# A change to a kernel

A Trainium2 kernel in raw Bass. Each change is traced through the code before it is run; then its result is given, and at the end why.

## The inputs

From the reference program:

~~~python
kernel_name = 'mk_prb_d1_jaxref_r4_c99b77'
~~~

The reference program's inputs, by name, type and shape:

~~~text
L0_attn_hidden_states: float32 [4, 2048, 256]
L0_attn_Wq: float32 [256, 256]
L0_attn_bq: float32 [256]
L0_attn_Wk: float32 [256, 256]
L0_attn_bk: float32 [256]
L0_attn_Wv: float32 [256, 256]
L0_attn_bv: float32 [256]
L0_attn_Wo: float32 [256, 256]
L0_attn_bo: float32 [256]
L0_ffn_wg: float32 [256, 16]
L0_ffn_bg: float32 [16]
L0_ffn_w1: float32 [16, 256, 64]
L0_ffn_b1: float32 [16, 64]
L0_ffn_w2: float32 [16, 64, 256]
L0_ffn_b2: float32 [16, 256]
L0_ffn_gamma: float32 [256]
L0_ffn_beta: float32 [256]
~~~

## The kernel

This version passes the check below. Parts that the changes do not touch are left out, as marked.

~~~python
from contextlib import ExitStack
import concourse.bass as bass
from concourse import mybir
from concourse.alu_op_type import AluOpType as ALU
F32 = mybir.dt.float32
BF16 = mybir.dt.bfloat16
I32 = mybir.dt.int32
F32R = mybir.dt.float32r
RING = 4
ACT = mybir.ActivationFunctionType
AX = mybir.AxisListType
ds = bass.ds
P = 128
B, S, D = 4, 2048, 256
H = 16
HD = D // H
E, F = 16, 64
TOPK_TOKENS = S // 2
TOKENS = B * S
TILES = TOKENS // P
BLK = 512
TPB = BLK // P
NBLK = TOKENS // BLK
BPS = S // BLK
ST = S // P
KC = D // P
EP = E // 2
HEADS = B * H
# ... lines 29 to 38 stand in the diff
        self.eng, self.sem, self.base, self.n = eng, sem, base, 0
    def __call__(self, ins):
        self.n += 1
        ins.then_inc(self.sem, 1)
        self.eng.wait_ge(self.sem, self.base + self.n)
def wait_apart(eng, sem, value, passed):
    eng.wait_ge(sem, value)
    eng.sem_inc(passed, 1)
def build(nc, x, wqT, wkT, wvT, woT, bq, bk, bv, bo, wg, bg, w1, b1, w2, b2, gamma, beta, out):
    top = ExitStack()
    with top:
        def sb(name, shape, dt=F32, ctx=top):
            return ctx.enter_context(nc.sbuf_tensor(name, shape, dt))
        def ps(name, shape, ctx):
# ... lines 53 to 60 stand in the diff
        passed = [sem(f"passed_{e}") for e in ("dve", "pe", "pool")]
        x_blocks = x.rearrange("(n t p) d -> n p t d", p=P, t=TPB)
        out_blocks = out.rearrange("(n t p) d -> n p t d", p=P, t=TPB)
        tok_all = sb("tok_all", [P, NBLK, KC * BLK])
        v_all = sb("v_all", [P, B, H, ST, HD])
        ident = sb("ident", [P, P])
        warm = sb("warm", [P, 1])
        early = ExitStack()
        with early:
            b2_rows = sb("b2_rows", [PARTS * E, D], BF16, ctx=early)
            b1_col = sb("b1_col", [P, EP], ctx=early)
# ... lines 72 to 92 left out
        num_ring = [sb("num0", [P, KC, BLK])]
        inv_ring = [sb("inv0", [H * PARTS, BLK], BF16)]
        inv_parts = sb("inv_parts", [P, PARTS, BLK], BF16)
        spread = sb("spread", [H * PARTS, D], BF16)
# ... lines 97 to 104 left out
def norm(nc, sem, sb, ps, t):
# ... lines 106 to 140 left out
    with nc.Block() as block:
# ... lines 142 to 153 left out
        def _(dve):
# ... lines 155 to 192 left out
            with dve.Fori(0, (NBLK - 4) // 2) as i:
                for k in range(2):
                    turn = i * 2 + 1 + k
# ... lines 196 to 206 left out
        def _(pool):
# ... lines 208 to 210 left out
            pool.affine_select(out=t["ident"][:, :], in_=t["ident"][:, :], compare_op=ALU.not_equal,
                               fill=1.0, base=0, pattern=[[-1, P]], channel_multiplier=1).then_inc(ident_made, 1)
            pool.sem_inc(rstd_done, 2)
            with pool.Fori(0, NBLK // 2) as i:
                for u in range(2):
                    blk = i * 2 + u
                    wait_apart(pool, mv_done, blk + 1, t["passed"][2])
                    pool.tensor_scalar(var[u][:, :], mv[u][:, :, 1], EPS_LN, None, ALU.add).then_inc(pool_chain, 1)
# ... lines 219 to 228 left out
            pool.tensor_tensor(b2_parts[:, 2, :], b2_left[:, :], b2_parts[:, 1, :], ALU.subtract).then_inc(b2_split, 1)
        @block.scalar
        def _(act):
            for loads, landed in ((now, now_in), (later, later_in)):
                for dst, src in loads:
                    act.dma_start(dst, src).then_inc(landed, 16)
            act.wait_ge(ident_made, 1)
            act.activation(t["warm"][:, :], t["ident"][:, 0:1], ACT.Copy)
            act.sem_inc(ps_freed, 2)
            with act.Fori(0, NBLK // 2) as i:
                for u in range(2):
                    blk = i * 2 + u
                    for c in range(KC):
# ... lines 242 to 244 left out
                        act.activation(xT[u][:, c, :], xT_ps[c][:, :], ACT.Copy).then_inc(xT_copied, 1)
                        act.activation(tok_all[:, ds(blk, 1), c * BLK:(c + 1) * BLK].rearrange("p n s -> p (n s)"),
                                       xT_ps[c][:, :], ACT.Copy).then_inc(ps_freed, 1)
        @block.tensor
        def _(pe):
            pe.sem_inc(transposed, 2)
            pe.sem_inc(projected, 2 * TPB)
            def transpose(blk, u):
                pe.wait_ge(xn_done, blk + 3)
                for c in range(KC):
                    pe.wait_ge(ps_freed, blk * 2 + c + 1)
                    for k in range(TPB):
                        ins = pe.transpose(xT_ps[c][:, k * P:(k + 1) * P], xn[u][:, k, c * P:(c + 1) * P], t["ident"][:, :])
                    ins.then_inc(transposed, 1)
            def project_tokens(blk, u):
                pe.wait_ge(xT_copied, blk * 2 + 2)
                for k in range(TPB):
# ... lines 262 to 264 left out
                    for c in range(KC):
                        ins = pe.matmul(vg_ps[:, k, 0:D + E], xT[u][:, c, k * P:(k + 1) * P], t["wvg_sb"][:, c, :],
                                        start=(c == 0), stop=(c == KC - 1))
                    ins.then_inc(projected, 1)
# ... lines 269 to 271 left out
            with pe.Fori(0, NBLK // 2 - 1) as i:
                for k in range(2):
                    transpose(i * 2 + k + 1, 1 - k)
                    project_tokens(i * 2 + k, k)
            transpose(NBLK - 1, 1)
            project_tokens(NBLK - 2, 0)
            project_tokens(NBLK - 1, 1)
# ... lines 279 to 286 stand in the diff
    biases = [t["bqs_col"], t["bqs_col"], t["bk_col"], t["bk_col"]]
# ... lines 288 to 298 stand in the diff
    masked, mask_stored = sem("p_masked"), sem("p_mask_stored")
    chain = sem("p_chain")
    loop_chain = sem("p_loop_chain")
    lg = t["logits"]
    work = sb("work", [P, 4, TILES, E])
# ... lines 304 to 306 left out
    order = sb("order", [P, E])
    denom = sb("denom", [P, ST, E])
    gt = sb("gt", [B * E, S])
# ... lines 310 to 313 left out
    TOP = 30
    power = sb("power", [B * E, TOP + 1])
    bits = sb("bits", [B * E, TOP + 1], I32)
    power_i = sb("power_i", [B * E, TOP + 1], I32)
    cand = sb("cand", [B * E, 1], I32)
    drop = sb("drop", [B * E, 1], I32)
    count = sb("count", [B * E, 1])
    need = sb("need", [B * E, 1])
    ordered = sem("p_ordered")
    with nc.Block() as block:
        @block.tensor
        def _(pe):
# ... lines 326 to 332 stand in the diff
                                            t["tok_all"][:, ds(blk, 1), c * BLK:(c + 1) * BLK].rearrange("p n s -> p (n s)"),
                                            start=(c == 0), stop=(c == KC - 1))
                        ins.then_inc(scored, 1)
            chunks(0, NBLK // 4)
            pe.wait_ge(routed, 1)
            for s in range(ST):
                ins = pe.transpose(route_ps[:, s * P:(s + 1) * P], tmp[:, s * B:(s + 1) * B, :].rearrange("p b e -> p (b e)"),
                                   t["ident"][:, :])
            ins.then_inc(route_t, 1)
# ... lines 342 to 397 stand in the diff
                sp.sem_inc(stored[m], 16)
# ... lines 399 to 412 stand in the diff
        def _(dve):
            do = Chain(dve, chain)
            wide = lambda a: a[:, :].unsqueeze(2).broadcast_to([P, TILES, E])
            do(dve.tensor_reduce(red[:, :], lg[:, :, :], AX.X, ALU.max))
            dve.tensor_tensor(lg[:, :, :], lg[:, :, :], wide(red), ALU.subtract).then_inc(shifted, 1)
            dve.wait_ge(exped, 1)
            do(dve.tensor_reduce(red[:, :], ex[:, :, :], AX.X, ALU.add))
            do(dve.reciprocal(red[:, :], red[:, :]))
            do(dve.tensor_tensor(ex[:, :, :], ex[:, :, :], wide(red), ALU.mult))
# ... lines 422 to 459 left out
            STEP, UNROLL = 3, 3
            UPPER = TOP - 15
            for begin, weights in ((0, upper), (UPPER, route_ps[:, :])):
                with dve.Fori(begin // UNROLL, (begin + UPPER) // UNROLL) as i:
                    step = Chain(dve, loop_chain, i * (STEP * UNROLL))
                    for j in range(UNROLL):
                        try_bit(step, i * UNROLL + j, weights)
            try_bit(do, TOP, route_ps[:, :], last=True)
            bound = cand[:, :].bitcast(F32)
            do(dve.tensor_scalar(gt[:, :], route_ps[:, :], bound, None, ALU.is_gt, ALU.add, accum_out=count[:, :]))
            do(dve.tensor_scalar(need[:, :], count[:, :], -1.0, float(TOPK_TOKENS), ALU.mult, ALU.add))
            do(dve.tensor_scalar(eq[:, :], route_ps[:, :], bound, None, ALU.is_equal))
            do(dve.tensor_tensor_scan(cum[:, :], eq[:, :], eq[:, :], 0.0, ALU.add, ALU.max))
# ... lines 473 to 489 stand in the diff
    w1_lo = sb("w1_lo", [P, KC, E * F], F32R)
    w2_hi = sb("w2_hi", [P, EP, D], F32R)
    w2_lo = sb("w2_lo", [P, EP, D], F32R)
    mask_bc = [sb(f"mask_bc{q}", [P, QTR, BLK], BF16) for q in range(2)]
    mask_rows = sb("mask_rows", [PARTS * E, BLK], BF16)
# ... lines 495 to 514 left out
    pieces = [*([(w1_raw[q], w1_hi[:, :, w1_cols[q]], w1_lo[:, :, w1_cols[q]])] for q in range(4)),
              [(g[k][:, :], *(flat(w)[:, k * BLK:(k + 1) * BLK] for w in (w2_hi, w2_lo))) for k in range(2)],
              [(flat(z), *(flat(w)[:, 2 * BLK:4 * BLK] for w in (w2_hi, w2_lo)))]]
    piece_in = [sem(f"e_piece_in{k}") for k in range(len(pieces))]
# ... lines 519 to 525 left out
    rounded = sem("e_rounded")
    split = sem("e_split")
# ... lines 528 to 536 left out
    with nc.Block() as block:
        @block.sync
        def _(sp):
            def masks(blk, q):
                for k in range(2):
                    src = t["mask_b"].rearrange("(b e k) s -> b k e s", b=B, k=2)[
                        ds(blk // BPS, 1), k, q * QTR:(q + 1) * QTR, ds((blk % BPS) * BLK, BLK)]
                    sp.dma_start(mask_bc[q % 2][k * F:(k + 1) * F, :, :],
                                 src.broadcast_to([F, QTR, BLK])).then_inc(masks_in[q % 2], 16)
            def tokens(blk):
                src = t["mask_b"][ds((blk // BPS) * E, E), ds((blk % BPS) * BLK, BLK)]
                sp.dma_start(mask_rows[:, :], src.unsqueeze(0).broadcast_to([PARTS, E, BLK])).then_inc(loaded, 16)
                sp.dma_start(x_in[:, :, :], t["x_blocks"][ds(blk, 1)].rearrange("n p t d -> (n p) t d")).then_inc(loaded, 16)
# ... lines 550 to 561 left out
            def step(blk, following=True):
                for q in range(4):
                    if q < 2 or following:
                        sp.wait_ge(gated, blk * EP + (q + 1) * QTR)
                        masks(blk + q // 2, (q + 2) % 4)
                    if q == 1 and not (isinstance(blk, int) and blk == 0):
                        sp.wait_ge(based, blk + 2)
                        tokens(blk)
# ... lines 570 to 574 left out
        def _(pe):
            pe.sem_inc(used, 2)
            def hide(blk, u, e):
# ... lines 578 to 582 left out
                pair = slice(e * P, (e + 1) * P)
# ... lines 584 to 651 left out
        def _(dve):
# ... lines 653 to 659 left out
            def renormalise(blk):
                dve.wait_ge(loaded, (blk + 1) * 32)
                for k in range(TPB):
                    st = stats[:, ds(blk * TPB + k, 1), :].rearrange("p n s -> p (n s)")
                    ins = dve.tensor_scalar(z[:, k, :], x_in[:, k, :], st[:, 0:1], st[:, 1:2], ALU.subtract, ALU.mult)
# ... lines 665 to 672 left out
            def statistics(blk):
                dve.wait_ge(z_done, blk * TPB + 2 * TPB)
                for k in range(TPB):
                    ins = dve.bn_stats(bn[:, k, :], z[:, k, :])
                ins.then_inc(bn_done, 1)
                wait_apart(dve, bn_done, blk + 1, t["passed"][0])
                for k in range(TPB):
                    ins = dve.bn_aggr(mv[:, k, :], bn[:, k, :])
                ins.then_inc(mv_done, 1)
            def scale(blk):
                dve.wait_ge(rstd_done, blk + 1)
                for k in range(TPB):
                    ins = dve.tensor_scalar(z[:, k, :], z[:, k, :], mv[:, k, 0:1], rstd[:, k:k + 1], ALU.subtract, ALU.mult)
                ins.then_inc(normed, 1)
            def times_gamma(blk):
                dve.wait_ge(normed, blk + 1)
                dve.tensor_tensor(z[:, :, :], z[:, :, :], t["gamma_bc"][:, :].unsqueeze(1).broadcast_to([P, TPB, D]),
                                  ALU.mult).then_inc(scaled, 1)
            def split_xn(blk, u):
                dve.wait_ge(xn_rounded, blk + 1)
                dve.tensor_tensor(xn_lo[u][:, :], xn(blk), xn_hi[u][:, :].bitcast(F32), ALU.subtract).then_inc(xn_split, 1)
# ... lines 694 to 708 left out
            for k, piece in enumerate(pieces):
                dve.wait_ge(piece_rounded, k + 1)
                for src, hi, lo in piece:
                    ins = dve.tensor_tensor(lo, src, hi.bitcast(F32), ALU.subtract)
                ins.then_inc(piece_split, 1)
# ... lines 714 to 724 left out
        def _(pool):
            pool.sem_inc(based, 2)
            def split_units(blk, e):
                n = blk * EP + e
                pool.wait_ge(rounded, n + 1)
                pool.tensor_tensor(g_lo[e % 2][:, :], g[e % 2][:, :], g_hi[e % 2][:, :].bitcast(F32), ALU.subtract).then_inc(split, 1)
# ... lines 731 to 735 left out
            def finish(blk):
                pool.wait_ge(shifted, blk + 1)
                pool.wait_ge(scaled, blk + 1)
                pool.tensor_tensor(tok_all[:, ds(blk, 1), :].rearrange("p n (k d) -> p (n k) d", k=TPB),
                                   z[:, :, :], x_in[:, :, :], ALU.add).then_inc(based, 1)
            def block_step(blk, last=True):
                for e in range(EP):
                    split_units(blk, e)
                    if last and e == AHEAD - 1:
                        invert(blk - 1)
                    if last and e == AHEAD + 1:
                        finish(blk - 1)
            block_step(0, last=False)
            with pool.Fori(1, NBLK) as blk:
                block_step(blk)
            invert(NBLK - 1)
# ... lines 752 to 782 stand in the diff
    exped = sem("a_exped")
# ... lines 784 to 1020 stand in the diff
                    dve.wait_ge(piece, n * PAIRS + p + 1)
                    if p == 0 and not (isinstance(n, int) and n < R):
# ... lines 1023 to 1029 stand in the diff
                for r in range(R):
                    maxima(i * R + r, r)
            maxima(HEADS - 1, (HEADS - 1) % R)
            dve.wait_ge(sums_in, 16)
            invert_sums(dve, t, sums, sem_inv_chain, sums_inverted)
def sum_rows(t, half):
    return t["att_dram"].rearrange("n (j r) s -> (n j) r s", r=VW)[half * P:(half + 1) * P, HD, :]
def invert_sums(dve, t, sums, chain_sem, done):
    chain, parts = Chain(dve, chain_sem), t["inv_parts"]
    chain(dve.reciprocal(sums[:, :], sums[:, :]))
# ... lines 1040 to 1042 left out
    dve.tensor_copy(parts[:, PARTS - 1, :], sums[:, :]).then_inc(done, 1)
def load_block(eng, t, blk, u):
# ... lines 1045 to 1047 left out
    for c in range(KC):
        heads = ds((blk // BPS) * H + c * (H // KC), H // KC)
        eng.dma_start(t["num_ring"][u][:, c, :], sums_at[heads, j, 0:HD, :].rearrange("n j r s -> (n j) r s")).then_inc(t["out_loaded"][u], 16)
    eng.dma_start(t["inv_ring"][u][:, :], inverses[ds((blk // BPS) * H, H), j].rearrange("n j k s -> (n j) k s")).then_inc(t["out_loaded"][u], 16)
def output(nc, sem, sb, ps, t):
# ... lines 1053 to 1057 left out
    rounded, split = sem("o_rounded"), sem("o_split")
    num, inv, loaded = t["num_ring"], t["inv_ring"], t["out_loaded"]
    LOADS = KC + 1
    first = lambda u: 16 if u == 0 else 0
    sums = sb("sums2", [P, BLK])
    sums_in, sums_inverted, inv_chain = sem("o_sums_in"), sem("o_sums_inverted"), sem("o_inv_chain")
# ... lines 1064 to 1066 left out
    stored = [sem(f"o_stored{u}") for u in range(2)]
# ... lines 1068 to 1071 left out
    with nc.Block() as block:
        @block.sync
        def _(sp):
            sp.dma_start(sums[:, :], sum_rows(t, 1)).then_inc(sums_in, 16)
            for blk in range(1, RING):
                load_block(sp, t, blk, blk)
            sp.wait_ge(sums_inverted, 1)
            sp.dma_start(t["inverse_dram"][P:2 * P], t["inv_parts"][:, :, :]).then_inc(sums_in, 16)
            def reload(i):
                for u in range(RING):
                    sp.wait_ge(split, (i - 1) * RING + u + 1)
# ... lines 1083 to 1086 left out
            sp.wait_ge(sums_in, 32)
# ... lines 1088 to 1090 left out
        def _(dve):
# ... lines 1092 to 1096 left out
            def add(i, u):
# ... lines 1098 to 1118 left out
        def _(pe):
            def hand_out(i, u):
                pe.wait_ge(loaded[u], (i + 1) * 16 * LOADS + first(u))
                pe.wait_ge(divided, i * RING + u + 1)
                for c in range(KC):
                    ins = pe.matmul(inv_ps[u % 2][:, c, :], t["spread"][:, c * P:(c + 1) * P], inv[u][:, :], start=True, stop=True)
# ... lines 1125 to 1169 left out
            def store(i, u):
                blk = i * RING + u
                act.wait_ge(added, blk * 2 + 6)
                act.dma_start(t["out_blocks"][ds(blk, 1)].rearrange("n p t d -> (n p) t d"), res[u % 2][:, :, :]).then_inc(stored[u % 2], 16)
# ... lines 1174 to 1210 left out
~~~

## The check

Each version is built for the chip and then run in the instruction-level simulator with its race detector on. The run must end, and the outputs must be finite and agree with the reference within bounds. A version can fail by a data race, a semaphore race, a deadlock, NaN or inf, wrong values, a read of memory that it has not written, or a refusal by the build. The simulator fills memory that was never written with NaN and refuses most reads of bytes that still belong to an earlier tile.

## Change 1, to the kernel above

~~~diff
--- before.py
+++ after.py
@@ -29,10 +29,9 @@
 EPS_LN, EPS_GATE = 1e-5, 1e-6
 SCALE = float(HD) ** -0.5
 PARTS = 3
-Q_ORDER = [(0, 3), (1, 2), (2, 1)]
-K_ORDER = [(0, 3), (0, 2), (0, 1)]
-FEAT = 6 * HD
-SHIFT = PARTS
+FEAT = 3 * HD
+LOWER, UPPER = 0, 64
+SHIFT = 2
 VW = 32
 class Chain:
     def __init__(self, eng, sem, base=0):
@@ -53,8 +52,8 @@
             return ctx.enter_context(nc.psum_tensor(name, shape, F32))
         def sem(name):
             return top.enter_context(nc.semaphore(name))
-        q_parts = nc.dram_tensor("q_parts", [PARTS, B * D, S], BF16).ap()
-        k_parts = nc.dram_tensor("k_parts", [PARTS, B * D, S], BF16).ap()
+        q_parts = nc.dram_tensor("q_parts", [2, B * D, S], F32).ap()
+        k_parts = nc.dram_tensor("k_parts", [2, B * D, S], F32).ap()
         att_dram = nc.dram_tensor("att_dram", [HEADS, P, BLK], F32).ap()
         mask_b = nc.dram_tensor("mask_b", [B * E, S], BF16).ap()
         inverse_dram = nc.dram_tensor("inverse_dram", [HEADS * BPS, PARTS, BLK], BF16).ap()
@@ -279,8 +278,7 @@
 def project(nc, sem, sb, ps, t):
     M = 2 * KC
     f32s = [sb(f"f32s{m}", [P, BLK]) for m in range(M)]
-    rest = [sb(f"rest{m}", [P, BLK]) for m in range(M)]
-    parts = [sb(f"parts{m}", [P, PARTS, BLK], BF16) for m in range(M)]
+    parts = [sb(f"parts{m}", [P, 2, BLK], F32R) for m in range(M)]
     qk_ps = [ps(f"qk_ps{m}", [P, BLK]) for m in range(M)]
     route_ps = ps("route_ps", [B * E, S])
     weights = [t["wqT_sb"], t["wqT_sb"], t["wkT_sb"], t["wkT_sb"]]
@@ -288,11 +286,8 @@
     scales = [SCALE, SCALE, 1.0, 1.0]
     targets = [t["q_parts"], t["q_parts"], t["k_parts"], t["k_parts"]]
     scored = sem("p_scored")
-    first = sem("p_first")
-    rest_done = sem("p_rest")
-    second = sem("p_second")
-    third = sem("p_third")
-    rest_last, third_last = sem("p_rest_last"), sem("p_third_last")
+    rounded = sem("p_rounded")
+    split = sem("p_split")
     stored = [sem(f"p_stored{m}") for m in range(M)]
     shifted, exped = sem("p_shifted"), sem("p_exped")
     routed, route_t = sem("p_routed"), sem("p_route_t")
@@ -326,7 +321,7 @@
             def chunks(lo, hi):
                 with pe.Fori(lo, hi) as blk:
                     for m in range(M):
-                        pe.wait_ge(first, blk * M + m + 1)
+                        pe.wait_ge(rounded, blk * M + m + 1)
                         for c in range(KC):
                             half = m % KC
                             ins = pe.matmul(qk_ps[m][:, :], weights[m][:, c, half * P:(half + 1) * P],
@@ -342,56 +337,29 @@
             chunks(NBLK // 4, NBLK)
         @block.scalar
         def _(act):
-            act.sem_inc(first, M)
+            act.sem_inc(rounded, M)
             act.wait_ge(shifted, 1)
             act.activation(ex[:, :, :], lg[:, :, :], ACT.Exp).then_inc(exped, 1)
-            def take_first(n, m, blk):
-                act.wait_ge(scored, n + 1)
-                act.wait_ge(rest_done, n + 1)
-                act.activation(f32s[m][:, :], qk_ps[m][:, :], ACT.Identity, bias=biases[m][:, m % KC:m % KC + 1], scale=scales[m])
-                act.wait_ge(stored[m], blk * 16 + 16)
-                act.activation(parts[m][:, 0, :], qk_ps[m][:, :], ACT.Identity, bias=biases[m][:, m % KC:m % KC + 1],
-                               scale=scales[m]).then_inc(first, 1)
-            def take_second(n, m):
-                act.wait_ge(rest_done, n + 1 + M)
-                act.activation(parts[m][:, 1, :], rest[m][:, :], ACT.Copy).then_inc(second, 1)
-            take_first(0, 0, 0)
-            with act.Fori(0, NBLK - 1) as blk:
+            with act.Fori(0, NBLK) as blk:
                 for m in range(M):
-                    take_first(blk * M + m + 1, (m + 1) % M, blk + (m + 1) // M)
-                    take_second(blk * M + m, m)
-            last = (NBLK - 1) * M
-            for m in range(M):
-                if m + 1 < M:
-                    take_first(last + m + 1, m + 1, NBLK - 1)
-                act.wait_ge(rest_last, m + 1)
-                act.activation(parts[m][:, 1, :], rest[m][:, :], ACT.Copy).then_inc(second, 1)
+                    act.wait_ge(scored, blk * M + m + 1)
+                    act.wait_ge(split, blk * M + m + 1)
+                    act.activation(f32s[m][:, :], qk_ps[m][:, :], ACT.Identity, bias=biases[m][:, m % KC:m % KC + 1], scale=scales[m])
+                    act.wait_ge(stored[m], blk * 16 + 16)
+                    act.activation(parts[m][:, 0, :], qk_ps[m][:, :], ACT.Identity, bias=biases[m][:, m % KC:m % KC + 1],
+                                   scale=scales[m]).then_inc(rounded, 1)
             act.wait_ge(masked, 1)
             act.dma_start(t["mask_b"], mask16).then_inc(mask_stored, 16)
             act.wait_ge(mask_stored, 16)
         @block.gpsimd
         def _(pool):
-            pool.sem_inc(rest_done, M)
-            pool.sem_inc(third, M)
+            pool.sem_inc(split, M)
             pool.iota(order_i[:, :], pattern=[[-1, E]], base=E, channel_multiplier=0)
             pool.iota(power_i[:, :], pattern=[[-1, TOP + 1]], base=127 + TOP, channel_multiplier=0).then_inc(ordered, 1)
-            def take_rest(n, m):
-                pool.wait_ge(first, n + 1 + M)
-                pool.wait_ge(third, n + 1)
-                pool.tensor_tensor(rest[m][:, :], f32s[m][:, :], parts[m][:, 0, :], ALU.subtract).then_inc(rest_done, 1)
-            def take_third(n, m):
-                pool.wait_ge(second, n + 1)
-                pool.tensor_tensor(parts[m][:, 2, :], rest[m][:, :], parts[m][:, 1, :], ALU.subtract).then_inc(third, 1)
-            take_rest(0, 0)
-            with pool.Fori(0, NBLK - 2) as blk:
+            with pool.Fori(0, NBLK) as blk:
                 for m in range(M):
-                    take_rest(blk * M + m + 1, (m + 1) % M)
-                    take_third(blk * M + m, m)
-            last = (NBLK - 2) * M
-            for m in range(M):
-                if m + 1 < M:
-                    take_rest(last + m + 1, m + 1)
-                take_third(last + m, m)
+                    pool.wait_ge(rounded, blk * M + m + 1 + M)
+                    pool.tensor_tensor(parts[m][:, 1, :], f32s[m][:, :], parts[m][:, 0, :].bitcast(F32), ALU.subtract).then_inc(split, 1)
         @block.sync
         def _(sp):
             for m in range(M):
@@ -399,14 +367,11 @@
             def store(blk, m):
                 row = (blk // BPS) * D + (m % KC) * P
                 sp.dma_start(targets[m][:, ds(row, P), ds((blk % BPS) * BLK, BLK)].rearrange("r p s -> p r s"),
-                             parts[m][:, :, :]).then_inc(stored[m], 16)
-            with sp.Fori(0, NBLK - 1) as blk:
+                             parts[m][:, :, :].bitcast(F32)).then_inc(stored[m], 16)
+            with sp.Fori(0, NBLK) as blk:
                 for m in range(M):
-                    sp.wait_ge(third, blk * M + m + 1 + M)
+                    sp.wait_ge(split, blk * M + m + 1 + M)
                     store(blk, m)
-            for m in range(M):
-                sp.wait_ge(third_last, m + 1)
-                store(NBLK - 1, m)
             for m in range(M):
                 sp.wait_ge(stored[m], 16 * NBLK + 16)
         @block.vector
@@ -473,17 +438,6 @@
             do(dve.scalar_tensor_tensor(eq[:, :], cum[:, :], need[:, :], eq[:, :], ALU.is_le, ALU.mult))
             do(dve.tensor_tensor(gt[:, :], gt[:, :], eq[:, :], ALU.add))
             dve.tensor_copy(mask16, gt[:, :]).then_inc(masked, 1)
-            last = (NBLK - 1) * M
-            def last_third(m):
-                dve.wait_ge(second, last + m + 1)
-                dve.tensor_tensor(parts[m][:, 2, :], rest[m][:, :], parts[m][:, 1, :], ALU.subtract).then_inc(third_last, 1)
-            for m in range(M):
-                dve.wait_ge(first, last + m + 1 + M)
-                dve.wait_ge(third, last + m + 1)
-                dve.tensor_tensor(rest[m][:, :], f32s[m][:, :], parts[m][:, 0, :], ALU.subtract).then_inc(rest_last, 1)
-                if m:
-                    last_third(m - 1)
-            last_third(M - 1)
 def experts(nc, sem, sb, ps, t):
     QTR = EP // 4
     w1_hi = sb("w1_hi", [P, KC, E * F], F32R)
@@ -752,31 +706,36 @@
             finish(NBLK - 1)
 def attend(nc, sem, sb, ps, t):
     R = 3
-    q_feat = [sb(f"q_feat{r}", [FEAT + SHIFT, S], BF16) for r in range(R)]
-    k_feat = [sb(f"k_feat{r}", [FEAT + SHIFT, S], BF16) for r in range(R)]
+    U = 6
+    QB = S // BLK
+    PAIRS = ST * 2
+    EARLY = 10
+    TURN_AT, TURN_AFTER = 13, 1
+    LAG = 2
+    SLOTS = ST * QB + 1
+    LOADS = 4
+    ROUNDS = (HEADS - 4) // U
+    q_feat = [sb(f"q_feat{r}", [P, S], F32R) for r in range(2)]
+    k_feat = [sb(f"k_feat{r}", [P, S], F32R) for r in range(2)]
     prob = [sb(f"prob{r}", [P, S]) for r in range(R)]
     v_head = [sb(f"v_head{r}", [P, ST, VW]) for r in range(R)]
-    att = [sb(f"att{r}", [P, BLK]) for r in range(R)]
+    att = [sb(f"att{r}", [P, BLK]) for r in range(2)]
     half_max = [sb(f"half_max{r}", [P, ST, 2]) for r in range(R)]
     row_max = [sb(f"row_max{r}", [P, ST]) for r in range(R)]
-    left = sb("left", [P, ST])
-    minus_one = sb("minus_one", [P, ST])
-    shift = sb("shift", [P, SHIFT, ST], BF16)
-    shift_t = sb("shift_t", [SHIFT * ST, P], BF16)
-    ident16 = sb("ident16", [P, P], BF16)
+    shift = sb("shift", [P, SHIFT, ST], F32R)
+    shift_t = sb("shift_t", [SHIFT * ST, P], F32R)
     s_ps = [ps(f"s_ps{r}", [P, BLK]) for r in range(R)]
     m_ps = [ps(f"m_ps{r}", [P, 2 * BLK]) for r in range(2)]
     a_ps = ps("a_ps", [P, BLK])
-    QB = S // BLK
-    PAIRS = ST * 2
-    shift_ps = m_ps[0][:, :].bitcast(BF16)[0:SHIFT * ST, 0:P]
-    fed = [sem(f"a_fed{r}") for r in range(R)]
-    LOADS = len(Q_ORDER) + len(K_ORDER)
+    LOW, UP = slice(LOWER, LOWER + FEAT), slice(UPPER, UPPER + FEAT + SHIFT)
+    SHIFT_ROWS = slice(UPPER + FEAT, UPPER + FEAT + SHIFT)
+    fed_low = [sem(f"a_fed_low{r}") for r in range(2)]
+    fed_up = [sem(f"a_fed_up{r}") for r in range(2)]
     piece = sem("a_piece")
     maxed = sem("a_maxed")
     row_maxed = sem("a_row_maxed")
+    shift_rounded = sem("a_shift_rounded")
     shift_done = sem("a_shift")
-    shift_turned = sem("a_turned")
     shift_read = sem("a_shift_read")
     shift_in = sem("a_shift_in")
     scored = sem("a_scored")
@@ -784,237 +743,237 @@
     weighed = sem("a_weighed")
     v_ready = sem("a_v_ready")
     att_read = sem("a_att_read")
-    att_out = [sem(f"a_att_out{r}") for r in range(R)]
-    chain_sem = sem("a_chain")
+    att_out = [sem(f"a_att_out{r}") for r in range(2)]
     sums_in, sums_inverted, sem_inv_chain = sem("a_sums_in"), sem("a_sums_inverted"), sem("a_inv_chain")
-    sums = sb("sums", [P, BLK])
-    spread_f, spread_chain = sb("spread_f", [H * PARTS, D]), sem("a_spread")
-    consts, consts16, ones_made = sem("a_consts"), sem("a_consts16"), sem("a_ones_made")
-    PER = 2
-    EARLY = 5 * PER
-    AFTER = ST - 4
-    assert EARLY + (AFTER - 1) * PER == PAIRS
-    TURN_AT = AFTER + 2
-    TURN_PIECE = (TURN_AT - AFTER) * PER
-    LINKS = 4
+    sums = t["num_ring"][0][:, 0, :]
+    spread_f, spread_chain = prob[2][0:H * PARTS, 0:D], sem("a_spread")
+    ones_set, ones_made = sem("a_ones_set"), sem("a_ones_made")
+    def slot(g, kt, qb, turn=True):
+        return 1 + g * SLOTS + kt * QB + qb + (turn and (kt, qb) > (TURN_AT, TURN_AFTER))
+    def turn_slot(g):
+        return 1 + g * SLOTS + TURN_AT * QB + TURN_AFTER + 1
+    def tile(g, kt):
+        return g * ST + kt
     with nc.Block() as block:
         @block.gpsimd
         def _(pool):
+            pool.memset(prob[0][96:P, :], 1.0).then_inc(ones_set, 1)
             for r in range(R):
-                pool.memset(v_head[r][:, :, :], 1.0)
-            pool.memset(minus_one[:, :], -1.0).then_inc(consts, 1)
-            pool.wait_ge(consts, 1)
+                pool.memset(v_head[r][:, :, :], 1.0).then_inc(ones_set, 1)
+            pool.wait_ge(ones_set, 1 + R)
+            pool.memset(spread_f, 1.0).then_inc(spread_chain, 1)
+            pool.wait_ge(spread_chain, 1)
+            pool.affine_select(out=spread_f, in_=spread_f, compare_op=ALU.is_ge, fill=0.0, base=0,
+                               pattern=[[-PARTS, H], [0, HD]], channel_multiplier=1).then_inc(spread_chain, 1)
+            pool.wait_ge(spread_chain, 2)
+            pool.affine_select(out=spread_f, in_=spread_f, compare_op=ALU.is_ge, fill=0.0, base=PARTS - 1,
+                               pattern=[[PARTS, H], [0, HD]], channel_multiplier=-1).then_inc(spread_chain, 1)
+            pool.wait_ge(spread_chain, 3)
+            pool.tensor_copy(t["spread"][:, :], spread_f).then_inc(spread_chain, 1)
+            pool.wait_ge(spread_chain, 4)
             def copy_v(n, r):
                 pool.tensor_copy(v_head[r][:, :, 0:HD],
                                  t["v_all"][:, :, :, :, :].rearrange("p b h s d -> p (b h) s d")[:, ds(n, 1)].rearrange("p n s d -> p (n s) d")
                                  ).then_inc(v_ready, 1)
             def split_shift(n, r):
-                pool.wait_ge(row_maxed, n + 1)
-                if not (isinstance(n, int) and n == 0):
-                    pool.wait_ge(shift_turned, n)
-                do = Chain(pool, chain_sem, n * LINKS)
-                do(pool.tensor_tensor(shift[:, 0, :], row_max[r][:, :], minus_one[:, :], ALU.mult))
-                do(pool.tensor_tensor(left[:, :], row_max[r][:, :], shift[:, 0, :], ALU.add))
-                do(pool.tensor_tensor(shift[:, 1, :], left[:, :], minus_one[:, :], ALU.mult))
-                do(pool.tensor_tensor(left[:, :], left[:, :], shift[:, 1, :], ALU.add))
-                pool.tensor_tensor(shift[:, 2, :], left[:, :], minus_one[:, :], ALU.mult).then_inc(shift_done, 1)
-            pool.memset(spread_f[:, :], 1.0).then_inc(spread_chain, 1)
-            pool.wait_ge(spread_chain, 1)
-            pool.affine_select(out=spread_f[:, :], in_=spread_f[:, :], compare_op=ALU.is_ge, fill=0.0, base=0,
-                               pattern=[[-PARTS, H], [0, HD]], channel_multiplier=1).then_inc(spread_chain, 1)
-            pool.wait_ge(spread_chain, 2)
-            pool.affine_select(out=spread_f[:, :], in_=spread_f[:, :], compare_op=ALU.is_ge, fill=0.0, base=PARTS - 1,
-                               pattern=[[PARTS, H], [0, HD]], channel_multiplier=-1).then_inc(spread_chain, 1)
-            pool.wait_ge(spread_chain, 3)
-            pool.tensor_copy(t["spread"][:, :], spread_f[:, :]).then_inc(spread_chain, 1)
-            pool.wait_ge(spread_chain, 4)
-            for r in range(R):
-                pool.memset(k_feat[r][FEAT:FEAT + SHIFT, :], 1.0).then_inc(ones_made, 1)
-            pool.wait_ge(ones_made, R)
+                pool.wait_ge(shift_rounded, n + 1)
+                pool.tensor_tensor(shift[:, 1, :], row_max[r][:, :], shift[:, 0, :].bitcast(F32), ALU.subtract).then_inc(shift_done, 1)
             for n in range(R):
                 copy_v(n, n)
             split_shift(0, 0)
-            with pool.Fori(0, (HEADS - R - 1) // R) as i:
-                for r in range(R):
-                    n = i * R + R + r
-                    split_shift(n - R + 1, (r + 1) % R)
-                    pool.wait_ge(weighed, (n - R + 1) * ST + 3)
-                    copy_v(n, r)
-            for n in range(HEADS - 1, HEADS + R - 1):
-                split_shift(n - R + 1, (n + 1) % R)
-                if n < HEADS:
-                    pool.wait_ge(weighed, (n - R + 1) * ST + 3)
-                    copy_v(n, n % R)
+            def step(g, r, following=True, more=True):
+                if more:
+                    pool.wait_ge(weighed, tile(g, 0) + R)
+                    copy_v(g + 2, (r + 2) % R)
+                if following:
+                    split_shift(g + 1, (r + 1) % R)
+            step(0, 0, more=False)
+            with pool.Fori(0, ROUNDS) as i:
+                for r in range(1, U + 1):
+                    step(i * U + r, r)
+            for g in range(1 + ROUNDS * U, HEADS):
+                step(g, g, following=g + 1 < HEADS, more=g + 2 < HEADS)
         @block.sync
         def _(sp):
-            def feed(n, r):
-                for parts, feat, order in ((t["q_parts"], q_feat[r], Q_ORDER), (t["k_parts"], k_feat[r], K_ORDER)):
-                    at = 0
-                    for first, count in order:
-                        rows = parts[:, ds(n * HD, HD), :]
-                        if parts is t["q_parts"]:
-                            src = rows[first:first + 1].broadcast_to([count, HD, S])
-                        else:
-                            src = rows[first:first + count]
-                        sp.dma_start(feat[at:at + count * HD, :], src).then_inc(fed[r], 16)
-                        at += count * HD
-            def put_shift(n, r):
+            def feed(n, u, where, done):
+                q, k = (t[w][:, ds(n * HD, HD), :] for w in ("q_parts", "k_parts"))
+                pair, single = slice(where, where + 2 * HD), slice(where + 2 * HD, where + FEAT)
+                sp.dma_start(q_feat[u][pair, :].bitcast(F32), q).then_inc(done[u], 16)
+                sp.dma_start(k_feat[u][pair, :].bitcast(F32), k[0:1].broadcast_to([2, HD, S])).then_inc(done[u], 16)
+                sp.dma_start(q_feat[u][single, :].bitcast(F32), q[0:1].rearrange("k d s -> (k d) s")).then_inc(done[u], 16)
+                sp.dma_start(k_feat[u][single, :].bitcast(F32), k[1:2].rearrange("k d s -> (k d) s")).then_inc(done[u], 16)
+            def put_shift(n, u):
                 sp.wait_ge(shift_read, n + 1)
-                sp.dma_start(q_feat[r][FEAT:FEAT + SHIFT, :].rearrange("k (q p) -> k q p", p=P),
-                             shift_t[:, :]).then_inc(shift_in, 16)
+                sp.dma_start(q_feat[u][SHIFT_ROWS, :].bitcast(F32).rearrange("k (q p) -> k q p", p=P),
+                             shift_t[:, :].bitcast(F32)).then_inc(shift_in, 16)
             def put_att(g, r):
                 sp.wait_ge(att_read, g + 2)
                 sp.dma_start(t["att_dram"][ds(g, 1)].rearrange("n p s -> (n p) s"), att[r][:, :]).then_inc(att_out[r], 16)
-            for r in range(R):
+            for r in range(2):
                 sp.sem_inc(att_out[r], 16)
-            for n in range(R):
-                feed(n, n)
+            for n in range(2):
+                feed(n, n, LOWER, fed_low)
+            sp.wait_ge(ones_made, 2)
+            feed(0, 0, UPPER, fed_up)
+            sp.wait_ge(piece, PAIRS)
+            feed(2, 0, LOWER, fed_low)
             put_shift(0, 0)
-            def step(g, r, more=True):
-                put_shift(g + 1, (r + 1) % R)
-                if more:
-                    sp.wait_ge(scored, (g + 1) * ST * QB)
-                    feed(g + R, r)
-                put_att(g, r)
-            with sp.Fori(0, (HEADS - R - 1) // R) as i:
-                for r in range(R):
-                    step(i * R + r, r)
-            for g in range(HEADS - R - 1, HEADS - 1):
-                step(g, g % R, g + R < HEADS)
-                if g == HEADS - R:
-                    for r in range(R):
-                        sp.wait_ge(att_out[r], 16 * (HEADS // 2 // R + 2))
-                    sp.dma_start(sums[:, :], sum_rows(t, 0)).then_inc(sums_in, 16)
-                if g == HEADS - 2:
-                    sp.wait_ge(sums_inverted, 1)
-                    sp.dma_start(t["inverse_dram"][0:P], t["inv_parts"][:, :, :]).then_inc(sums_in, 16)
+            def step(g, r, first=False, following=True, third=True):
+                if following:
+                    if not first:
+                        sp.wait_ge(scored, slot(g, 0, 0))
+                    feed(g + 1, (r + 1) % 2, UPPER, fed_up)
+                if not first:
+                    put_att(g - 1, (r - 1) % 2)
+                if following:
+                    put_shift(g + 1, (r + 1) % 2)
+                if third:
+                    sp.wait_ge(piece, (g + 2) * PAIRS)
+                    feed(g + 3, (r + 3) % 2, LOWER, fed_low)
+            step(0, 0, first=True)
+            with sp.Fori(0, ROUNDS) as i:
+                for r in range(1, U + 1):
+                    step(i * U + r, r)
+            for g in range(1 + ROUNDS * U, HEADS):
+                step(g, g, following=g + 1 < HEADS, third=False)
+                if g == HEADS - 3:
+                    for u in range(2):
+                        sp.wait_ge(att_out[u], 16 * (HEADS // 4 + 1))
+                    sp.dma_start(sums, sum_rows(t, 0)).then_inc(sums_in, 16)
             sp.dma_start(t["woT_sb"][:, :, :], t["woT"].rearrange("(c p) n -> p c n", p=P)).then_inc(t["out_loaded"][0], 16)
+            sp.wait_ge(sums_inverted, 1)
+            sp.dma_start(t["inverse_dram"][0:P], t["inv_parts"][:, :, :]).then_inc(sums_in, 16)
             sp.wait_ge(sums_in, 32)
             load_block(sp, t, 0, 0)
-            put_att(HEADS - 1, (HEADS - 1) % R)
-            for r in range(R):
-                sp.wait_ge(att_out[r], 16 * (len(range(r, HEADS, R)) + 1))
+            put_att(HEADS - 1, (HEADS - 1) % 2)
+            for u in range(2):
+                sp.wait_ge(att_out[u], 16 * (HEADS // 2 + 1))
         @block.scalar
         def _(act):
             act.sem_inc(exped, R)
             act.sem_inc(att_read, 1)
-            def exps(g, it, r, kt, shift_of=None):
-                for qb in range(QB):
-                    n = (g * ST + kt) * QB + qb
-                    c = (r * ST + kt) * QB + qb
-                    if kt == TURN_AT - 1 and qb == QB - 1 and shift_of is not None:
-                        read_shift(shift_of)
-                    if qb == 0:
-                        act.wait_ge(weighed, g * ST + kt + 1)
-                    act.wait_ge(scored, n + 1)
-                    act.activation(prob[(c // QB) % R][:, qb * BLK:(qb + 1) * BLK], s_ps[c % R][:, :], ACT.Exp).then_inc(exped, 1)
-            def read_shift(n):
-                act.wait_ge(shift_turned, n + 1)
-                act.activation(shift_t[:, :], shift_ps, ACT.Copy).then_inc(shift_read, 1)
+            act.wait_ge(ones_set, 1)
+            act.wait_ge(spread_chain, 4)
+            for u in range(2):
+                act.activation(k_feat[u][96:P, :], prob[0][96:P, :], ACT.Copy).then_inc(ones_made, 1)
+            def exp(g, r, kt, qb, turn):
+                if qb == 0:
+                    act.wait_ge(weighed, tile(g, kt) + 1)
+                act.wait_ge(scored, slot(g, kt, qb, turn) + 1)
+                act.activation(prob[tile(r, kt) % R][:, qb * BLK:(qb + 1) * BLK], s_ps[slot(r, kt, qb, turn) % R][:, :],
+                               ACT.Exp).then_inc(exped, 1)
+            def round_shift(n, r):
+                act.wait_ge(row_maxed, n + 1)
+                act.activation(shift[:, 0, :], row_max[r % R][:, :], ACT.Copy).then_inc(shift_rounded, 1)
+            def read_shift(n, c, u, first=False):
+                act.wait_ge(scored, c + 1)
+                if not first:
+                    act.wait_ge(shift_in, n * 16)
+                act.activation(shift_t[:, :], s_ps[u][0:SHIFT * ST, 0:P], ACT.Copy).then_inc(exped, 1)
+                act.sem_inc(shift_read, 1)
             def collect(g, it, r):
-                act.wait_ge(weighed, (g + 1) * ST + 3)
-                act.wait_ge(att_out[r], it * 16 + 16)
-                act.activation(att[r][:, :], a_ps[:, :], ACT.Copy).then_inc(att_read, 1)
-            read_shift(0)
-            exps(0, 0, 0, 0)
-            with act.Fori(0, HEADS // R) as i:
-                for r in range(R):
-                    g = i * R + r
-                    for kt in range(1, ST):
-                        exps(g, i, r, kt, g + 1)
-                    exps(g + 1, i + (r + 1) // R, (r + 1) % R, 0)
-                    collect(g, i, r)
-            g = HEADS - 1
-            for kt in range(1, ST):
-                exps(g, g // R, g % R, kt)
-            collect(g, g // R, g % R)
+                act.wait_ge(weighed, tile(g + 1, 0) + R)
+                act.wait_ge(att_out[r % 2], (it * (U // 2) + r // 2) * 16 + 16)
+                act.activation(att[r % 2][:, :], a_ps[:, :], ACT.Copy).then_inc(att_read, 1)
+            def step(g, it, r, first=False, following=True):
+                for kt in range(ST):
+                    for qb in range(QB):
+                        exp(g, r, kt, qb, following)
+                        if following and (kt, qb) == (TURN_AT - 1, QB - 2):
+                            round_shift(g + 1, r + 1)
+                        if following and (kt, qb) == (TURN_AT, TURN_AFTER):
+                            read_shift(g + 1, turn_slot(g), turn_slot(r) % R)
+                    if kt == LAG - 1 and not first:
+                        collect(g - 1, it, r - 1)
+            round_shift(0, 0)
+            read_shift(0, 0, 0, first=True)
+            step(0, 0, 0, first=True)
+            with act.Fori(0, ROUNDS) as i:
+                for r in range(1, U + 1):
+                    step(i * U + r, i, r)
+            for g in range(1 + ROUNDS * U, HEADS):
+                step(g, 0, g, following=g + 1 < HEADS)
+            collect(HEADS - 1, 0, HEADS - 1)
         @block.tensor
         def _(pe):
             pe.sem_inc(weighed, R)
-            def pass1(n, r, p, shift_before=True):
-                pe.wait_ge(maxed, n * PAIRS + p + 1)
-                if p == TURN_PIECE and shift_before:
-                    pe.wait_ge(shift_read, n)
+            def wait_fed(n_r, it, done):
+                pe.wait_ge(done[n_r % 2], (it * (U // 2) + n_r // 2 + 1) * 16 * LOADS)
+            def pass1(n, it, r, p, k):
+                if k == 0:
+                    if p == 0:
+                        wait_fed(r, it, fed_low)
+                    pe.wait_ge(maxed, n * PAIRS + p + 1)
                 qt, half = divmod(p, 2)
-                for k in range(2):
-                    key = half * 2 * BLK + k * BLK
-                    ins = pe.matmul(m_ps[p % 2][:, k * BLK:(k + 1) * BLK], q_feat[r][0:FEAT, qt * P:(qt + 1) * P],
-                                    k_feat[r][0:FEAT, key:key + BLK], start=True, stop=True)
-                ins.then_inc(piece, 1)
-            def turn(n, more=True):
-                if more:
-                    pe.wait_ge(maxed, (n + 1) * PAIRS + TURN_PIECE - 1 + 2)
+                key = half * 2 * BLK + k * BLK
+                ins = pe.matmul(m_ps[p % 2][:, k * BLK:(k + 1) * BLK], q_feat[r % 2][LOW, qt * P:(qt + 1) * P],
+                                k_feat[r % 2][LOW, key:key + BLK], start=True, stop=True)
+                if k == 1:
+                    ins.then_inc(piece, 1)
+            def turn(n, c, u):
+                pe.wait_ge(exped, c + 1)
                 wait_apart(pe, shift_done, n + 1, t["passed"][1])
-                pe.transpose(shift_ps, shift[:, :, :].rearrange("p k q -> p (k q)"), ident16[:, :]).then_inc(shift_turned, 1)
-            def score(g, r, kt, qb):
-                n = (g * ST + kt) * QB + qb
-                c = (r * ST + kt) * QB + qb
-                pe.wait_ge(exped, n + 1)
-                pe.matmul(s_ps[c % R][:, :], k_feat[r][:, kt * P:(kt + 1) * P], q_feat[r][:, qb * BLK:(qb + 1) * BLK],
-                          start=True, stop=True).then_inc(scored, 1)
-            def weigh(g, r, kt):
+                pe.transpose(s_ps[u][0:SHIFT * ST, 0:P], shift[:, :, :].rearrange("p k q -> p (k q)").bitcast(F32),
+                             t["ident"][:, :]).then_inc(scored, 1)
+            def score(g, it, r, kt, qb, turn):
+                if (kt, qb) == (0, 0):
+                    wait_fed(r, it, fed_up)
+                    pe.wait_ge(shift_in, (g + 1) * 16)
+                pe.wait_ge(exped, slot(g, kt, qb, turn) + 1)
+                pe.matmul(s_ps[slot(r, kt, qb, turn) % R][:, :], k_feat[r % 2][UP, kt * P:(kt + 1) * P],
+                          q_feat[r % 2][UP, qb * BLK:(qb + 1) * BLK], start=True, stop=True).then_inc(scored, 1)
+            def weigh(g, r, kt, turn):
                 if kt == 0:
                     pe.wait_ge(v_ready, g + 1)
                     pe.wait_ge(att_read, g + 1)
-                pe.wait_ge(exped, (g * ST + kt) * QB + QB + R)
+                pe.wait_ge(exped, slot(g, kt, QB - 1, turn) + 1 + R)
                 for qb in range(QB):
-                    ins = pe.matmul(a_ps[qb * VW:(qb + 1) * VW, :], v_head[r][:, kt, :],
-                                    prob[(r * ST + kt) % R][:, qb * BLK:(qb + 1) * BLK],
+                    ins = pe.matmul(a_ps[qb * VW:(qb + 1) * VW, :], v_head[r % R][:, kt, :],
+                                    prob[tile(r, kt) % R][:, qb * BLK:(qb + 1) * BLK],
                                     start=(kt == 0), stop=(kt == ST - 1))
                 ins.then_inc(weighed, 1)
-            def wait_fed(r, it):
-                pe.wait_ge(fed[r % R], (it + r // R + 1) * 16 * LOADS)
-            def key_tile(g, r, kt, last, pieces, between=lambda: None):
-                score(g, r, kt, 0)
-                for qb, p in enumerate(pieces):
-                    pass1(*p)
-                    score(g, r, kt, qb + 1)
-                if not pieces:
-                    score(g, r, kt, 1)
-                    score(g, r, kt, 2)
-                if last is not None:
-                    weigh(*last)
-                between()
-                score(g, r, kt, 3)
-            def step(g, r, it, following=True, after=True):
-                nr, ar = (r + 1) % R, (r + 2) % R
-                for kt in range(1, AFTER):
-                    p = EARLY + (kt - 1) * PER
-                    pieces = [(g + 1, nr, p + k) for k in range(PER)] if following else []
-                    key_tile(g, r, kt, (g, r, kt - 1), pieces)
-                if after:
-                    wait_fed(r + 2, it)
-                early = [[(g + 2, ar, j * PER + k) for k in range(PER)] if after else [] for j in range(EARLY // PER)]
-                for j, kt in enumerate(range(AFTER, ST)):
-                    turns = following and kt == TURN_AT - 1
-                    key_tile(g, r, kt, (g, r, kt - 1), early[j],
-                             **({"between": lambda: turn(g + 1, after)} if turns else {}))
-                if following:
-                    pe.wait_ge(shift_in, (g + 2) * 16)
-                    key_tile(g + 1, nr, 0, (g, r, ST - 1), early[-1])
-                else:
-                    weigh(g, r, ST - 1)
-            pe.wait_ge(consts16, 1)
-            wait_fed(0, 0)
+            def step(g, it, r, first=False, following=True, after=True):
+                def half(kt, k):
+                    p = 2 * kt + EARLY + k
+                    if p < PAIRS and following:
+                        return lambda j: pass1(g + 1, it, r + 1, p, j)
+                    if p >= PAIRS and after:
+                        return lambda j: pass1(g + 2, it, r + 2, p - PAIRS, j)
+                    return lambda j: None
+                for kt in range(ST):
+                    a, b = half(kt, 0), half(kt, 1)
+                    score(g, it, r, kt, 0, following)
+                    a(0)
+                    a(1)
+                    score(g, it, r, kt, 1, following)
+                    if following and kt == TURN_AT:
+                        turn(g + 1, turn_slot(g), turn_slot(r) % R)
+                    if kt >= LAG:
+                        weigh(g, r, kt - LAG, following)
+                    elif not first:
+                        weigh(g - 1, r - 1, ST + kt - LAG, True)
+                    score(g, it, r, kt, 2, following)
+                    b(0)
+                    b(1)
+                    score(g, it, r, kt, 3, following)
             for p in range(PAIRS):
-                pass1(0, 0, p, shift_before=False)
-            wait_fed(1, 0)
-            for p in range(EARLY - PER):
-                if p == TURN_PIECE:
-                    turn(0)
-                pass1(1, 1, p)
-            pe.wait_ge(shift_in, 16)
-            pe.wait_ge(ones_made, R)
-            key_tile(0, 0, 0, None, [(1, 1, EARLY - PER + k) for k in range(PER)])
-            rounds = (HEADS - 2) // R
-            with pe.Fori(0, rounds) as i:
-                for r in range(R):
-                    step(i * R + r, r, i)
-            for g in range(rounds * R, HEADS):
-                step(g, g % R, g // R, following=g + 1 < HEADS, after=g + 2 < HEADS)
+                for k in range(2):
+                    pass1(0, 0, 0, p, k)
+            for p in range(EARLY):
+                if p == EARLY // 2:
+                    turn(0, 0, 0)
+                for k in range(2):
+                    pass1(1, 0, 1, p, k)
+            step(0, 0, 0, first=True)
+            with pe.Fori(0, ROUNDS) as i:
+                for r in range(1, U + 1):
+                    step(i * U + r, i, r)
+            for g in range(1 + ROUNDS * U, HEADS):
+                step(g, 0, g, following=g + 1 < HEADS, after=g + 2 < HEADS)
+            for kt in range(ST - LAG, ST):
+                weigh(HEADS - 1, HEADS - 1, kt, False)
         @block.vector
         def _(dve):
-            dve.tensor_copy(ident16[:, :], t["ident"][:, :]).then_inc(consts16, 1)
             dve.sem_inc(maxed, 2)
             def maxima(n, r):
                 for p in range(PAIRS):
@@ -1023,7 +982,7 @@
                         dve.wait_ge(shift_done, n - R + 1)
                     dve.tensor_reduce(half_max[r][:, p // 2, p % 2:p % 2 + 1], m_ps[p % 2][:, :], AX.X, ALU.max).then_inc(maxed, 1)
                 dve.wait_ge(maxed, n * PAIRS + PAIRS + 2)
-                dve.tensor_reduce(row_max[r][:, :], half_max[r][:, :, :], AX.X, ALU.max).then_inc(row_maxed, 1)
+                dve.tensor_reduce(row_max[r][:, :], half_max[r][:, :, :], AX.X, ALU.max, negate=True).then_inc(row_maxed, 1)
             for n in range(R):
                 maxima(n, n)
             with dve.Fori(1, HEADS // R) as i:
~~~

### Trace

1. Hunks in order.
- Constants: `FEAT` 96 to 48, `SHIFT` 3 to 2, new `LOWER, UPPER = 0, 64`.
- `q_parts`, `k_parts` become [2, 1024, S] F32.
- `project`: `rest` goes, `parts` becomes [P, 2, BLK] F32R, semaphores `rounded` and `split` replace six.
- PE waits on `rounded`; ACT, POOL and SP loops become plain `Fori(0, NBLK)`; the DVE tail goes.
- `attend` allocation: `q_feat`, `k_feat` two each, [P, S] F32R; `att` two; `shift`, `shift_t` F32R; `fed_low`, `fed_up`, `shift_rounded`.
- `sums` aliases `num_ring[0]`, `spread_f` aliases `prob[2]`; POOL, SP, ACT, PE are rewritten around `slot`; the turn lands in `s_ps`.
- DVE: `ident16` goes, `negate=True` added.

2. `project`, M = 4. `rounded` and `split` start at 4, `stored[m]` at 16. PE at n waits `rounded >= n+1`, i.e. ACT's second activation of n-4, the last reader of `qk_ps[m]`. ACT waits `split >= n+1` (POOL's subtract of n-4 read `f32s[m]`), and `stored[m] >= blk*16+16`. POOL waits `rounded >= n+5`, ACT's item n. POOL's write of `parts[m][:, 1]` follows the earlier store through ACT's `stored` wait. The final count 16*16+16 = 272 matches sixteen stores plus the preset.

3. Numbers: SLOTS = 65, ROUNDS = 60//6 = 10. The loop covers g = 1..60, the tail 61..63. `slot(0,0,0)` = 1, `turn_slot(0)` = 55, `slot(0,13,2)` = 56, `slot(0,15,3)` = 65, `slot(1,0,0)` = 66. 6*65 = 390 and 6*16 = 96 divide by 3, so `r` gives the same bank as `g`. Slot c waits `exped >= c+1` with preset 3, i.e. slot c-3 read out. `read_shift` increments `exped` in slot order. For g = 63, `turn` False leaves slots contiguous. PSUM: 3+4+1 = 8 banks.

4. Rows. LOW = 0:48, UP = 64:114, SHIFT_ROWS = 112:114. `feed` UPPER writes 64:96 and 96:112; q rows are hi, lo, hi and k rows hi, hi, lo. ACT writes ones into `k_feat[u][96:P]` after `ones_set >= 1`; SP waits `ones_made >= 2` before overwriting 96:112. Rows 112:114 of k stay one; those of q come from `put_shift`, awaited by `shift_in >= (g+1)*16`. Rows 48:64 are never read. With the negated maximum, hi + lo adds -max. The lo·lo term is dropped; the Trainium skill does not say how F32R rounds.

5. Legality. F32R matmuls with K = 48 from partition 0 and K = 50 from partition 64 start on allowed tile rows. DMAs use `.bitcast(F32)` on their F32R tiles, so no cast runs on SP. The transpose is fp32 [128, 32] into [32, 128]. Whether the builder accepts DMA-written F32R operands is not visible. The Trainium skill, TensorE page and PSUM page, forbids different row tiles in one bank at once: LOW goes to `m_ps`, UP to `s_ps`, and the turn's bank is guarded by `exped >= c+1`.

6. Pass-1 schedule. In step g, p = 2kt+10+k: kt 0..10 finish head g+1 (p 10..31), kt 11..15 start head g+2 (p 0..9). LOWER of head g+3 overwrites buffer (g+1)%2 after `piece >= (g+2)*32`, which covers head g+1's last piece. `wait_fed` for head 3 (it 0, r 3): (0+1+1)*64 = 128 on `fed_low[1]`, its second feed. Tail g = 61, head 63: 32*64, the 32nd odd head. SP feeds LOWER up to head 63 at g = 60. A third feed into a buffer cannot start before PE passed the wait for the second, since it waits on `piece`.

7. UPPER feed. SP step g waits `scored >= slot(g,0,0)` = 1+65g, so slots 0..65g are done, including head g-1's last score (65g). That frees UP of buffer (g+1)%2. For g = 0, head 1 goes into fresh rows after `ones_made`. `put_shift(g+1)` follows the same wait in SP's stream.

8. Deadlock around the turn? ACT's `round_shift(g+1)` after exp (12,2) needs `row_maxed`, which needs p = 31, issued at kt = 10. PE's turn at (13,1) waits `shift_done`, produced by POOL after `weighed >= 16g+3`, i.e. head g-1's last weigh, issued at kt = 1. SP's order put_att(g-1), put_shift(g+1), piece wait, and the LOWER feed of head g+3 is needed only at kt = 11 of step g+1. In the prologue, `pass1(1)` p 0..4 precede `turn(0)`, DVE finishes `maxima(0)` without them, and `piece >= 32` is met early. No cycle appears.

9. `prob` and `a_ps`. exp of tile T waits `weighed >= T+1`, weigh T-3 done; PE issues score (kt,0) before weigh kt-2, and weigh kt-3 came earlier. `weigh` waits `exped >= slot+4`. weigh kt = 0 of head g runs at kt = 2 and waits `att_read >= g+1`, `collect(g-1)` at kt = 1, which waits `weighed >= 16g+3`. `att_out` for g-1 = 1: 16, the preset; for head 2: 32, put_att(0). Correct.

10. `shift` reuse. ACT writes `shift[:,0]` for head g+1 after exps that waited on `scored` beyond turn(g); POOL inherits that through `shift_rounded`. `read_shift(n)` waits `shift_in >= n*16` before rewriting `shift_t`. `row_max[r]` is rewritten only after `shift_done >= n-2`.

11. Aliases. `prob[2]` serves as `spread_f` until `spread_chain` reaches 4, and ACT waits for that. `prob[0][96:P]` is read by ACT's copy into `k_feat`, then written by ACT's exp(0,0,0), which waits on `scored >= 2`, behind `fed_up[0]`, behind SP's `ones_made >= 2`. `sums` is written by DMA, processed by DVE, and `load_block` overwrites it after `sums_inverted` and `sums_in >= 32`.

12. Does `sp.wait_ge(att_out[u], 16*17)` at g = 61 stay meaningful? 272 means sixteen puts per buffer, heads 0..31, the rows `sum_rows(t, 0)` reads. The count is long past (put_att(60) issued), and later puts on a buffer are chained through `collect`. The old wait was overshot likewise by value, and each increment up to 272 is uniquely ordered by that chain.

13. `ones_set`. POOL issues four memsets, each `.then_inc(ones_set, 1)`, with no wait between them; ACT waits `ones_set >= 1`. Could a `v_head` memset meet it first? The Trainium skill, GPSIMD Engine Reference, states strict FIFO per Q7 core and completion when all eight cores finish, so instruction 1 completes no later than 2. ACT's next line, `wait_ge(spread_chain, 4)`, sits behind POOL's `wait_ge(ones_set, 1 + R)` and closes the data order anyway.

14. `shift_read`. `act.activation(shift_t ...).then_inc(exped, 1)` is followed by `act.sem_inc(shift_read, 1)`. SP's `put_shift` waits only on `shift_read >= n+1` and then its DMA reads `shift_t`. The Trainium skill, PSUM page, states that an increment on a sequencer instruction can fire once earlier instructions are dispatched, not completed. No `wait_ge(exped, …)` stands between the two ACT lines. The removed code attached `shift_read` to the activation itself. For n = 0, SP's other waits are `ones_made` and `piece >= 32`, neither behind that copy. So ACT's write of `shift_t` and the DMA's read are unordered.

15. Weighing. The forecast rests on step 14: an unordered write and read of `shift_t` in SBUF, present from head 0 on every schedule. A DMA winning at head 0 would read unwritten bytes, but the missing order is the expected first report. A build refusal over F32R operands stays possible but unshown; counters and aliases close. A data race is forecast.

Verdict before the run: it fails with a data race (chance of passing: 14 in 100).

### Result

The version failed with a data race.

~~~text
RaceCondition: Serialization hazard (Pool instruction with Q7 core 0 writing SBUF partitions 96-111 then Pool instruction with Q7 core 6 writing SBUF partitions 96-111): the earlier instruction is Pool instruction #327 and engine Pool is only synchronized with Pool instructions through #326 when the current instruction issues; two Q7 cores both reading, or both writing, the same 16 SBUF partitions at the same time can corrupt data and hang the Pool engine (seen on trn2 hardware). Make the Pool engine wait for the earlier instruction's completion before it issues the current one.
Earlier instruction:
I-3045 :  PL Memset out=[dt.float32@prob0_set+196608:[[2048, 32], [1, 2048]]] mode=Const constant=1065353216  update:S[a_ones_set]++1
Current instruction:
I-3046 :  PL Memset out=[dt.float32@v_head0_set:[[512, 128], [1, 512]]] mode=Const constant=1065353216  update:S[a_ones_set]++1
~~~

## Trying a fix

The message names two Pool writes with no wait between them: #327, I-3045, the memset of `prob[0][96:P, :]`, and I-3046, the memset of `v_head[0]`. Pool cores are counted from the operand's start partition, so the first memset serves partitions 96-111 with core 0, while the second, from partition 0, serves them with core 6. The added line `pool.memset(prob[0][96:P, :], 1.0)` set this off; `wait_ge(ones_set, 1 + R)` comes only after both. A wait for count 1 before the loop is needed; it also keeps the later increments behind that count. The other `v_head` memsets and `spread_f` start at partition 0, so their cores agree. Separately, step 14's fault stands: `sem_inc(shift_read, 1)` does not follow completion of the copy into `shift_t`. ACT must first see `exped` at c + 1 + R.

~~~diff
--- before.py
+++ after.py
@@ -759,4 +759,5 @@
         def _(pool):
             pool.memset(prob[0][96:P, :], 1.0).then_inc(ones_set, 1)
+            pool.wait_ge(ones_set, 1)
             for r in range(R):
                 pool.memset(v_head[r][:, :, :], 1.0).then_inc(ones_set, 1)
@@ -871,4 +872,5 @@
                     act.wait_ge(shift_in, n * 16)
                 act.activation(shift_t[:, :], s_ps[u][0:SHIFT * ST, 0:P], ACT.Copy).then_inc(exped, 1)
+                act.wait_ge(exped, c + 1 + R)
                 act.sem_inc(shift_read, 1)
             def collect(g, it, r):
~~~

Pool now starts the `v_head` memsets only after the 96-127 write is complete. For `shift_t`, slot 0 brings `exped` from 3 to 4 and slot 55 of head 0 brings it to 59, both c + 1 + R, so ACT waits on its own finished copy and cannot deadlock. No memory or semaphore is added. The first fault stopped the run early, so a hidden race in the rewritten loops or a value error from the reduced F32R terms remains the main risk. Chance of passing: 84 in 100.

The patched version passed the check.

The run confirms that the two waits together pass; nothing was run on a chip. It does not prove the `exped` wait, since neither hunk was run alone. The first wait cures the reported hazard, and the second supplies the completion that step 14 found missing. Given up are the overlap of the first memset with the `v_head` memsets and ACT's freedom to issue past its `shift_t` copy. The change stays whole.

## Why change 1 failed

The deciding rule comes from the message: two Q7 cores may not both write, or both read, the same 16 SBUF partitions at once, here even in different tensors. By the message, this can corrupt data and hang the Pool engine, as seen on trn2 hardware. Before the change, the `k_feat` memsets at partition 96 stood between `pool.wait_ge(spread_chain, 4)` and `pool.wait_ge(ones_made, R)`, apart from those of `v_head`.

The trace in hindsight. The outcome was reached by a wrong cause: step 14, the `shift_read` gap, decided it, and the message does not report that pair. The patched version closes that gap too, but no run shows what it does alone. Step 15 is false in "the missing order is the expected first report". Step 13 examined the memsets only for ACT's wait; it credits "strict FIFO per Q7 core" to the GPSIMD reference, but the wording stands on the TensorE page, and the cited page's warning that consecutive Pool instructions are no barrier between cores went unused. The counts of steps 2, 3, 6, 7, 9 and 12 recompute. Step 11 leans on left-out lines of `invert_sums`. Step 5 credits the ban on different row tiles in one bank to the TensorE page too, but of these two pages only the PSUM page states it. The doubt of steps 5 and 15 is settled: the build accepted the F32R operands.

To carry over. When a change adds or moves a Pool compute instruction, compare the start partitions of its operands with those of every earlier Pool instruction that may still be running, and with those of every later one that may be issued while it is still running. Where different starts give the same 16 partitions to two different cores, and both write or both read them, even in different tensors, Pool must wait for the earlier instruction's completion before it issues the later one. Where the same core serves those partitions in both, this rule asks for no wait.
